# A change to a kernel

A Trainium2 kernel in raw Bass. Each change is traced through the code before it is run; then its result is given, and at the end why.

## The inputs

From the reference program:

~~~python
kernel_name = 'mk_gnn_preln_d2_gnn_r64_27f813'
~~~

The reference program's inputs, by name, type and shape:

~~~text
x: float32 [256, 1024]
src: int32 [8448]
dst: int32 [8448]
edge_weight: float32 [8448]
L0_gnn_W_hh: float32 [2048, 1024]
L0_gnn_b_hh: float32 [1024]
L0_gnn_W_oo: float32 [2048, 1024]
L0_gnn_b_oo: float32 [1024]
L0_gnn_W_ho: float32 [2048, 1024]
L0_gnn_b_ho: float32 [1024]
L0_gnn_W_a: float32 [1024, 1]
L0_gnn_b_a: float32 [1]
L0_gnn_W_hn: float32 [2048, 1024]
L0_gnn_b_hn: float32 [1024]
L0_gnn_W_on: float32 [2048, 1024]
L0_gnn_b_on: float32 [1024]
L1_gnn_bias: float32 [1024]
~~~

## The kernel

This version passes the check below. Parts that the changes do not touch are left out, as marked.

~~~python
import concourse.bass as bass
from concourse import mybir
from contextlib import ExitStack
P = 128
N = 256
NT = N // P
D = 1024
KC = D // P
HALF = 512
E = 8448
ET = E // P
NH = 64
GT = 6
OO_TILES = 5
HO0 = 1 + OO_TILES
HO_TILES = ET - HO0
PAIRS = HO_TILES // (2 * GT)
UNITS = 10
WSLOTS = 4
STEP = WSLOTS
RING = 3
NEG = -3.0e38
EPS = 1e-5
CAST = 1056
def gnn_block(nc, x, edge_ids, dst_row, edge_w, weights, bias_rows, b_oo, w_a, b_a, l1_bias, out):
    f32, f32r, bf16, i32 = mybir.dt.float32, mybir.dt.float32r, mybir.dt.bfloat16, mybir.dt.int32
    ALU = mybir.AluOpType
    ACT = mybir.ActivationFunctionType
    AX = mybir.AxisListType
    h_rows = nc.dram_tensor("h_rows", (N, D), f32, kind="Internal").ap()
    p_ho = nc.dram_tensor("p_ho", (N, D), f32, kind="Internal").ap()
    q_ho = nc.dram_tensor("q_ho", (N, D), f32, kind="Internal").ap()
    p_oo = nc.dram_tensor("p_oo", (N, D), f32, kind="Internal").ap()
    q_oo = nc.dram_tensor("q_oo", (N, D), f32, kind="Internal").ap()
    by_tile = lambda t: t.rearrange("(a p) d -> p a d", p=P)
    ctx = ExitStack()
    with ctx:
        sb = lambda name, shape, dt: ctx.enter_context(nc.sbuf_tensor(name, shape, dt))
        pb = lambda name, shape, dt: ctx.enter_context(nc.psum_tensor(name, shape, dt))
        sem = lambda name: ctx.enter_context(nc.semaphore(name))
        def shared(*makes):
            with ExitStack() as part:
                return [part.enter_context(nc.sbuf_tensor(*m)) for m in makes]
        _, hsh, hsl = shared(("t_low", [P, 2, NT, D], f32), ("hsh", [P, 2, KC, P], f32r),
                             ("hsl", [P, 2, KC, P], f32r))
        T = sb("T", [P, 4, NT, D], f32)
        AT, Wd, h2, h2T = shared(("AT", [P, NT, N], f32), ("Wd", [P, NT, N], f32), ("h2", [P, NT, N], f32),
                                 ("h2T", [P, NT, N], f32))
        W = sb("W", [P, WSLOTS, D], f32)
        Wh = sb("Wh", [P, WSLOTS, D], f32r)
        Wl = sb("Wl", [P, WSLOTS, D], f32r)
        xs = sb("xs", [P, NT, D], f32)
        h = sb("h", [P, NT, D], f32)
        hTh = sb("hTh", [P, KC, N], f32r)
        hTl = sb("hTl", [P, KC, N], f32r)
        G = sb("G", [P, GT, D], f32)
        wa = sb("wa", [P, D], f32)
        brep = sb("brep", [P, D], f32)
        brow = sb("brow", [4, D], f32)
        sel = sb("sel", [4, 4, P], f32)
        ids = sb("ids", [P, ET, 2], i32)
        idf = sb("idf", [P, ET, 2], f32)
        ew = sb("ew", [P, ET], f32)
        ewh = sb("ewh", [P, ET], f32r)
        ewl = sb("ewl", [P, ET], f32r)
        stage_p = sb("stage_p", [P, 2 * GT], i32)
        stage_q = sb("stage_q", [P, 2 * GT], i32)
        stage_h = sb("stage_h", [P, 2], i32)
        dstb = sb("dstb", [P, E], bf16)
        eqT = sb("eqT", [P, 2, NT, GT * P], bf16)
        negm = sb("negm", [P, NT, GT * P], bf16)
        masked = sb("masked", [P, NT, GT * P], bf16)
        ident = sb("ident", [P, P], f32)
        iota = sb("iota", [P, N], f32)
        pid = sb("pid", [P, NT], f32)
        zero = sb("zero", [P, HALF], bf16)
        bar = sb("bar", [P, 1], f32)
        st = sb("st", [P, NT, 2, 6], f32)
# ... lines 79 to 81 left out
        nb = sb("nb", [P, NT], f32)
# ... lines 83 to 91 left out
        exh = sb("exh", [P, GT], f32r)
        exl = sb("exl", [P, GT], f32r)
        ohd = sb("ohd", [P, RING, N], f32r)
        ohs = sb("ohs", [P, RING, N], bf16)
        R = sb("R", [P, RING, 4, N], f32r)
        A = sb("A", [P, NT, N], f32)
        den = sb("den", [P, NT], f32)
        psG = pb("psG", [P, 4, HALF], f32)
        psB = pb("psB", [P, 2, HALF], f32)
        psA = pb("psA", [P, NT, N], f32)
        psW = pb("psW", [P, NT, N], f32)
        psM = psB[:, 0, GT // 2 * P:GT // 2 * P + 3 * GT]
        rowsB = psB[:, :, 0:GT // 2 * P]
        s_x, s_ids, s_ew, s_wa, s_small, s_dstb = map(sem, ("x_in", "ids_in", "ew_in", "wa_in", "small_in", "dstb_in"))
        s_w = [sem(f"w_in{i}") for i in range(WSLOTS)]
        s_hi, s_lo, s_wused = sem("w_high_made"), sem("w_low_made"), sem("w_used")
        s_hTl, s_hsTl = sem("hT_low"), sem("hsT_low")
        s_ohs, s_prod = sem("src_onehot"), sem("src_products")
        s_lb = sem("l1_bias_in")
        s_const, s_pool = sem("const_made"), sem("pool_step")
        s_hst, s_hg = sem("h_stored"), [sem("hsrc_in"), sem("hdst_in")]
        s_tab = [sem("p_ho_stored"), sem("q_ho_stored"), sem("p_oo_stored"), sem("q_oo_stored")]
        s_gp = [sem(f"p_rows{i}") for i in range(GT)]
        s_gq = [sem(f"q_rows{i}") for i in range(GT)]
        s_claim = sem("slot_claimed")
        s_used = sem("rows_used")
        s_v, s_a, s_t = sem("vector_step"), sem("scalar_step"), sem("tensor_step")
        s_h, s_hT, s_hTc = sem("h_made"), sem("hT_made"), sem("hT_copied")
# ... lines 120 to 125 left out
        s_oh, s_ohu = sem("onehot_ready"), sem("onehot_used")
# ... lines 127 to 129 left out
        s_Wd, s_st2, s_sd2, s_nb2, s_h2 = sem("Wd_copied"), sem("var2"), sem("std2"), sem("norm2"), sem("h2_made")
        s_h2T, s_h2Tc, s_y, s_o, s_out = sem("h2T_made"), sem("h2T_copied"), sem("y_made"), sem("out_ready"), sem("out_stored")
        s_var, s_sd, s_nb = sem("var1"), sem("std1"), sem("norm1")
# ... lines 133 to 136 left out
        def _(sp):
            for t in range(NT):
                sp.dma_start(xs[:, t, :], by_tile(x)[:, t, :]).then_inc(s_x, 16)
            sp.dma_start(ids[:, :, :], edge_ids).then_inc(s_ids, 16)
            def load(v, s):
                row = (v * WSLOTS + s) * P
                sp.dma_start(W[:, s, :], weights[bass.ds(row, P), :]).then_inc(s_w[s], 16)
            for s in range(WSLOTS):
                load(0, s)
            sp.dma_start(ew[:, :], edge_w).then_inc(s_ew, 16)
            sp.dma_start(brow[:, :], bias_rows).then_inc(s_small, 16)
            sp.dma_start(bar[:, :], b_a.broadcast_to((P, 1))).then_inc(s_small, 16)
            for s in range(WSLOTS):
                sp.wait_ge(s_lo, s + 1)
                load(1, s)
            sp.dma_start(wa[:, :], w_a.broadcast_to((P, D))).then_inc(s_wa, 16)
            sp.dma_start(brep[:, :], b_oo.broadcast_to((P, D))).then_inc(s_wa, 16)
            with sp.Fori(2, UNITS * KC // WSLOTS) as v:
                for s in range(WSLOTS):
                    sp.wait_ge(s_lo, v * WSLOTS + s + 1 - WSLOTS)
                    load(v, s)
            sp.wait_ge(s_boo, NT)
            sp.dma_start(brep[:, :], l1_bias.broadcast_to((P, D))).then_inc(s_lb, 16)
            for t in range(NT):
                sp.wait_ge(s_o, t + 1)
                sp.dma_start(by_tile(out)[:, t, :], xs[:, t, :]).then_inc(s_out, 16)
            sp.wait_ge(s_out, 16 * NT)
        @block.gpsimd
        def _(pool):
            nc.gpsimd.memset(ident[:, :], 0.0).then_inc(s_pool, 1)
            nc.gpsimd.memset(sel[:, :, :], 0.0).then_inc(s_pool, 1)
            nc.gpsimd.memset(zero[:, :], 0.0)
            nc.gpsimd.memset(epst[:, :], EPS)
# ... lines 170 to 183 left out
            nc.gpsimd.tensor_copy(stage_q[:, :], ids[:, HO0:HO0 + 2 * GT, 1])
            nc.gpsimd.tensor_copy(idf[:, :, :], ids[:, :, :]).then_inc(s_pool, 1)
            pool.wait_ge(s_pool, 3)
            pool.wait_ge(s_hst, 16)
            for c in range(2):
                nc.gpsimd.indirect_dma_start(out=G[:, c, :], out_offset=None, in_=h_rows,
                                             in_offset=bass.IndirectOffsetOnAxis(ap=stage_h[:, c:c + 1], axis=0)
                                             ).then_inc(s_hg[c], 16)
            for c in range(E // CAST):
                pool.dma_start(dstb[:, c * CAST:(c + 1) * CAST],
                               dst_row[:, c * CAST:(c + 1) * CAST].broadcast_to((P, CAST))).then_inc(s_dstb, 16)
            def p_rows(n, slot, table, j):
                nc.gpsimd.indirect_dma_start(out=G[:, slot, :], out_offset=None, in_=table,
                                             in_offset=bass.IndirectOffsetOnAxis(ap=stage_p[:, j:j + 1], axis=0)
                                             ).then_inc(s_gp[slot], 16)
            def q_rows(lap, slot, table, j):
                pool.wait_ge(s_gp[slot], 16 * (lap + 1))
                pool.sem_inc(s_claim, 1)
                nc.gpsimd.indirect_dma_start(out=G[:, slot, :], out_offset=None, in_=table,
                                             in_offset=bass.IndirectOffsetOnAxis(ap=stage_q[:, j:j + 1], axis=0),
                                             compute_op=ALU.add).then_inc(s_gq[slot], 16)
            LAG = 3
            def stage(dst_tile, i, col, count, tile0):
                nc.gpsimd.tensor_copy(dst_tile[:, 0:count], ids[:, bass.ds(tile0, count), col])
            def pair(i, first, last):
                n0 = 2 * GT * i
                for j in range(2 * GT):
                    slot = j % GT
                    if not (first and j < GT):
                        pool.wait_ge(s_used, n0 + j + 1 - GT)
                        pool.sem_inc(s_claim, 1)
                    if first and j == 0:
                        pool.wait_ge(s_tab[0], 16)
                        pool.wait_ge(s_hsT, 4)
                    p_rows(n0 + j, slot, p_ho, j)
                    if j == LAG - 1 and not first:
                        for k in range(GT):
                            pool.wait_ge(s_gq[k], 16 * 2 * i)
                        pool.sem_inc(s_claim, 1)
                        nc.gpsimd.tensor_copy(stage_q[:, :], ids[:, bass.ds(HO0 + n0, 2 * GT), 1]
                                              ).then_inc(s_pool, 1)
                        pool.wait_ge(s_pool, 3 + 2 * i)
                        pool.sem_inc(s_claim, 1)
                    if j >= LAG:
                        if first and j == LAG:
                            pool.wait_ge(s_tab[1], 16)
                        k = j - LAG
                        q_rows(2 * i + k // GT, k % GT, q_ho, k)
                for k in range(2 * GT - LAG, 2 * GT):
                    q_rows(2 * i + k // GT, k % GT, q_ho, k)
                if not last:
                    nc.gpsimd.tensor_copy(stage_p[:, :], ids[:, bass.ds(HO0 + n0 + 2 * GT, 2 * GT), 0]
                                          ).then_inc(s_pool, 1)
                    pool.wait_ge(s_pool, 4 + 2 * i)
                    pool.sem_inc(s_claim, 1)
            pair(0, True, False)
            with pool.Fori(1, PAIRS - 1) as i:
                pair(i, False, False)
            pair(PAIRS - 1, False, True)
            nc.gpsimd.tensor_copy(stage_p[:, 0:OO_TILES], ids[:, 1:HO0, 0]).then_inc(s_pool, 1)
            for k in range(GT):
                pool.wait_ge(s_gq[k], 16 * 2 * PAIRS)
            nc.gpsimd.tensor_copy(stage_q[:, 0:OO_TILES], ids[:, 1:HO0, 1]).then_inc(s_pool, 1)
            pool.wait_ge(s_pool, 3 + 2 * (PAIRS - 1) + 2)
            pool.wait_ge(s_tab[2], 16)
            pool.wait_ge(s_tab[3], 16)
            for j in range(OO_TILES):
                pool.wait_ge(s_used, HO_TILES + j + 1 - GT)
                p_rows(HO_TILES + j, j, p_oo, j)
            for j in range(OO_TILES):
                q_rows(2 * PAIRS, j, q_oo, j)
        @block.scalar
        def _(act):
            steps = [0]
            def done(ins):
                steps[0] += 1
                ins.then_inc(s_a, 1)
                act.wait_ge(s_a, steps[0])
# ... lines 262 to 270 left out
            def high(q, slot, lap, first=False):
                act.wait_ge(s_w[slot], 16 * (lap + 1))
                if not first:
                    act.wait_ge(s_wused, q - WSLOTS + 1)
                nc.scalar.copy(Wh[:, slot, :], W[:, slot, :]).then_inc(s_hi, 1)
            def highs(q0, q1):
                for q in range(q0, q1):
                    high(q, q % WSLOTS, q // WSLOTS, first=q < WSLOTS)
            def evac(u, banks):
                act.wait_ge(s_wused, KC * (u + 1))
                for dst, src in banks:
                    nc.scalar.copy(dst, src).then_inc(s_evac, 1)
            def banks_to(tile):
                return [(tile[:, b // 2, b % 2 * HALF:(b % 2 + 1) * HALF], psG[:, b, :]) for b in range(4)]
# ... lines 285 to 302 left out
            act.wait_ge(s_evac, 8)
            act.dma_start(by_tile(q_ho), T[:, 1, :, :]).then_inc(s_tab[1], 16)
            highs(2 * KC + 3, 4 * KC)
            def exps(g):
                act.wait_ge(s_ed, g + 1)
                nc.scalar.activation(ex[:, :], ed[:, :], ACT.Exp).then_inc(s_ex, 1)
            def products(g, tile0):
                for k in range(GT):
                    act.wait_ge(s_ohs, g * GT + k + 1)
                    col = bass.ds(tile0 + k, 1)
                    for q, val in ((1, exl[:, k:k + 1]), (2, ewh[:, col]), (3, ewl[:, col])):
                        last = nc.scalar.activation(R[:, k % RING, q, :], ohs[:, k % RING, :], ACT.Copy,
                                                    scale=val.bitcast(f32))
                    last.then_inc(s_prod, 1)
            def step(g, q0, tile0):
                for s in range(STEP):
                    high(q0 + s, s, g + 2 * STEP)
                exps(g)
                products(g, tile0)
            step(0, 4 * KC, HO0)
            step(1, 4 * KC + STEP, HO0 + GT)
            act.wait_ge(s_tab[0], 16)
            act.wait_ge(s_tab[1], 16)
            evac(4, banks_to(T[:, 0, :, :]))
            with act.Fori(1, PAIRS - 1) as j:
                for r in range(2):
                    step(2 * j + r, (2 * j + r) * STEP + 4 * KC, HO0 + (2 * j + r) * GT)
                act.wait_ge(s_wused, KC * (j + 5))
                for b in range(4):
                    nc.scalar.copy(T[:, bass.ds(j, 1), b // 2, b % 2 * HALF:(b % 2 + 1) * HALF].rearrange("p a d -> p (a d)"),
                                   psG[:, b, :]).then_inc(s_evac, 1)
            act.dma_start(by_tile(p_oo), T[:, 0, :, :]).then_inc(s_tab[2], 16)
            act.wait_ge(s_boo, NT)
            act.dma_start(by_tile(q_oo), T[:, 1, :, :]).then_inc(s_tab[3], 16)
            g = 2 * PAIRS - 2
            highs(8 * KC, 8 * KC + 6)
            exps(g)
            highs(8 * KC + 6, 9 * KC)
            products(g, HO0 + g * GT)
            act.wait_ge(s_hst, 16)
            evac(8, [(h[0:NH, 0, b * HALF:(b + 1) * HALF], psG[0:NH, b, :]) for b in range(2)])
            highs(9 * KC, 9 * KC + 6)
            exps(g + 1)
            highs(9 * KC + 6, 10 * KC)
            products(g + 1, HO0 + (g + 1) * GT)
            evac(9, [(h[NH:P, 0, b * HALF:(b + 1) * HALF], psG[NH:P, b, :]) for b in range(2)]
                 + banks_to(h)[2:])
            exps(g + 2)
            products(g + 2, 0)
            for j in range(NT):
                act.wait_ge(s_AT, j + 1)
                nc.scalar.copy(AT[:, j, :], psB[:, j, 0:N]).then_inc(s_ATc, 1)
            act.wait_ge(s_ohu, GT * (2 * PAIRS + 1))
            nc.scalar.copy(Wd[:, :, :], psW[:, :, :]).then_inc(s_Wd, 1)
            for t in range(NT):
                act.wait_ge(s_st2, t + 1)
                nc.scalar.activation(sd[:, t:t + 1], mv[:, t, 1:2], ACT.Sqrt, bias=epst[:, 0:1]).then_inc(s_sd2, 1)
                act.wait_ge(s_nb2, t + 1)
                nc.scalar.activation(h2[:, t, :], xs[:, t, 0:N], ACT.Relu, bias=nb[:, t:t + 1],
                                     scale=rs[:, t:t + 1]).then_inc(s_h2, 1)
            for t in range(NT):
                act.wait_ge(s_h2T, t + 1)
# ... lines 365 to 367 left out
        def _(dve):
            steps = [0]
            def chain(ins):
                steps[0] += 1
                ins.then_inc(s_v, 1)
                dve.wait_ge(s_v, steps[0])
            def norm(t, var_sem, sd_sem, nb_sem, count):
                for b in range(2):
                    chain(nc.vector.bn_stats(st[:, t, b, :], xs[:, t, b * HALF:(b + 1) * HALF]))
                nc.vector.bn_aggr(mv[:, t, :], st[:, t, :, :].rearrange("p b s -> p (b s)")).then_inc(var_sem, 1)
            for t in range(NT):
                dve.wait_ge(s_x, 16 * NT)
                norm(t, s_var, None, None, 0)
            dve.wait_ge(s_sd, 1)
            chain(nc.vector.reciprocal(rs[:, :], sd[:, :]))
            nc.vector.scalar_tensor_tensor(out=nb[:, :], in0=mv[:, :, 0], scalar=-1.0, in1=rs[:, :],
                                           op0=ALU.mult, op1=ALU.mult).then_inc(s_nb, 1)
            def low(q, slot):
                dve.wait_ge(s_hi, q + 1)
                nc.vector.tensor_tensor(Wl[:, slot, :], W[:, slot, :], Wh[:, slot, :].bitcast(f32), ALU.subtract
                                        ).then_inc(s_lo, 1)
            def lows(q0, q1):
                for q in range(q0, q1):
                    low(q, q % WSLOTS)
# ... lines 392 to 408 left out
            dve.wait_ge(s_pool, 3)
            dve.wait_ge(s_dstb, E // CAST * 16)
            CH = 13
            def rows(g, par, k0, k1, hh=False):
                for k in range(k0, k1):
                    slot = k
                    dve.wait_ge(s_gq[slot], 16 * (g + 1))
                    nc.vector.scalar_tensor_tensor(out=G[:, slot, :], in0=G[:, slot, :], scalar=0.0, in1=wa[:, :],
                                                   op0=ALU.max, op1=ALU.mult, accum_out=lg[:, par, k:k + 1]
                                                   ).then_inc(s_used, 1)
            def logits(g, par, n_used):
                dve.wait_ge(s_used, n_used)
                nc.vector.tensor_scalar(lg[:, par, :], lg[:, par, :], bar[:, 0:1], None, ALU.add).then_inc(s_lg, 1)
            def post1(g, par, base, tile0):
                for c in range(NT):
                    dve_in = dstb[:, bass.ds(tile0 * P, GT * P)]
                    nc.vector.tensor_scalar(eqT[:, par, c, :], dve_in, pid[:, c:c + 1], None, ALU.is_equal
                                            ).then_inc(s_ind, 1)
                    nc.vector.tensor_scalar(negm[:, c, :], dve_in, pid[:, c:c + 1], NEG, ALU.not_equal, ALU.mult
                                            ).then_inc(s_v, 1)
                dve.wait_ge(s_v, base + 2)
                dve.wait_ge(s_bc, g + 1)
                dve.sem_inc(s_rowsok, 1)
                for c in range(NT):
                    nc.vector.tensor_tensor_reduce(
                        out=masked[:, c, :].rearrange("p (a e) -> p a e", a=2), in0=rowsB,
                        in1=negm[:, c, :].rearrange("p (a e) -> p a e", a=2), scale=1.0,
                        scalar=mx[:, 1 - par, c:c + 1], op0=ALU.add, op1=ALU.max,
                        accum_out=mx[:, par, c:c + 1]).then_inc(s_v, 1)
                dve.wait_ge(s_v, base + 4)
                nc.vector.tensor_tensor(ed[:, GT:GT + NT], mx[:, 1 - par, :], mx[:, par, :], ALU.subtract
                                        ).then_inc(s_v, 1)
                nc.vector.tensor_copy(msp[:, :, 0], mx[:, par, :]).then_inc(s_v, 1)
                dve.wait_ge(s_v, base + 6)
                nc.vector.tensor_tensor(mres[:, 0, :], mx[:, par, :], msp[:, :, 0], ALU.subtract).then_inc(s_v, 1)
                dve.wait_ge(s_v, base + 7)
                nc.vector.tensor_copy(msp[:, :, 1], mres[:, 0, :]).then_inc(s_v, 1)
                dve.wait_ge(s_v, base + 8)
                nc.vector.tensor_tensor(mres[:, 1, :], mres[:, 0, :], msp[:, :, 1], ALU.subtract).then_inc(s_v, 1)
                dve.wait_ge(s_v, base + 9)
                nc.vector.tensor_copy(msp[:, :, 2], mres[:, 1, :]).then_inc(s_m, 1)
            def post2(g, par, base):
                dve.wait_ge(s_mg, g + 1)
                nc.vector.tensor_reduce(mg[:, :], psM.rearrange("p (t s) -> p t s", s=3), AX.X, ALU.add
                                        ).then_inc(s_v, 1)
                dve.wait_ge(s_v, base + 10)
                nc.vector.tensor_tensor(ed[:, 0:GT], lg[:, par, :], mg[:, :], ALU.subtract).then_inc(s_ed, 1)
                dve.wait_ge(s_ex, g + 1)
                nc.vector.tensor_copy(exh[:, :], ex[:, 0:GT]).then_inc(s_v, 1)
                dve.wait_ge(s_v, base + 11)
                nc.vector.tensor_tensor(exl[:, :], ex[:, 0:GT], exh[:, :].bitcast(f32), ALU.subtract
                                        ).then_inc(s_v, 1)
                dve.wait_ge(s_v, base + 12)
            def post3(g, tile0, first):
                for k in range(GT):
                    r = k % RING
                    if not (first and k < RING):
                        dve.wait_ge(s_ohu, g * GT + k + 1 - RING)
                    col = bass.ds(tile0 + k, 1)
                    srcs = idf[:, col, 0]
                    nc.vector.tensor_scalar(ohs[:, r, :], iota[:, :], srcs, None, ALU.is_equal).then_inc(s_ohs, 1)
                    nc.vector.tensor_scalar(ohd[:, r, :], iota[:, :], idf[:, col, 1], None, ALU.is_equal)
                    nc.vector.tensor_scalar(R[:, r, 0, :], iota[:, :], srcs, exh[:, k:k + 1].bitcast(f32),
                                            ALU.is_equal, ALU.mult).then_inc(s_oh, 1)
            def post4(g, base):
                dve.wait_ge(s_ohu, GT * (g + 1))
                for c in range(NT):
                    last = nc.vector.scalar_tensor_tensor(out=A[:, c, :], in0=A[:, c, :],
                                                          scalar=ex[:, GT + c:GT + c + 1], in1=psA[:, c, :],
                                                          op0=ALU.mult, op1=ALU.add)
                last.then_inc(s_acc, 1)
            base0 = steps[0]
            def vbase(g):
                return base0 + g * (CH - 1)
            def step(g, par, first=False, chunks=STEP, tail=False):
                q0 = 4 * KC + g * STEP
                tile0 = HO0 + g * GT
                for k in range(2):
                    if chunks:
                        low(q0 + k, k)
                    rows(g + 1, 1 - par, k, k + 1)
                if not first:
                    dve.wait_ge(s_acc, g)
                post1(g, par, vbase(g), tile0)
                low(q0 + 2, 2)
                rows(g + 1, 1 - par, 2, 4)
                post2(g, par, vbase(g))
                low(q0 + 3, 3)
                rows(g + 1, 1 - par, 4, 5)
                post3(g, tile0, first)
                rows(g + 1, 1 - par, 5, 6)
                logits(g + 1, 1 - par, (g + 2) * GT)
                post4(g, 0)
            for k in range(GT):
                lows(2 * KC + 3 * k - (1 if k == GT - 1 else 0) * 0, min(2 * KC + 3 * k + 3, 4 * KC))
                rows(0, 0, k, k + 1)
            logits(0, 0, GT)
            dve.wait_ge(s_wused, KC * 4)
            nc.vector.scalar_tensor_tensor(out=psG[:, 0:2, :].rearrange("p b d -> p (b d)"),
                                           in0=psG[:, 0:2, :].rearrange("p b d -> p (b d)"), scalar=0.0,
                                           in1=wa[:, :], op0=ALU.max, op1=ALU.mult,
                                           accum_out=lg0[:, 0:1]).then_inc(s_hh, 1)
            step(0, 0, first=True)
            step(1, 1)
            with dve.Fori(1, PAIRS - 1) as j:
                step(2 * j, 0)
                step(2 * j + 1, 1)
            dve.wait_ge(s_evac, 8 + 4 * 2)
            for t in range(NT):
                nc.vector.tensor_tensor(T[:, 1, t, :], T[:, 1, t, :], brep[:, :], ALU.add).then_inc(s_boo, 1)
            g = 2 * PAIRS - 2
            tile0 = HO0 + g * GT
            lows(8 * KC, 8 * KC + 2)
            rows(g + 1, 1, 0, 1)
            lows(8 * KC + 2, 8 * KC + 4)
            rows(g + 1, 1, 1, 2)
            dve.wait_ge(s_acc, g)
            post1(g, 0, vbase(g), tile0)
            lows(8 * KC + 4, 8 * KC + 6)
            rows(g + 1, 1, 2, 4)
            post2(g, 0, vbase(g))
            lows(8 * KC + 6, 9 * KC)
            rows(g + 1, 1, 4, 5)
            post3(g, tile0, False)
            rows(g + 1, 1, 5, 6)
            logits(g + 1, 1, (g + 2) * GT)
            post4(g, 0)
            g = 2 * PAIRS - 1
            tile0 = HO0 + g * GT
            def oo_rows(j0, j1):
                for j in range(j0, j1):
                    dve.wait_ge(s_gq[j], 16 * (2 * PAIRS + 1))
                    nc.vector.scalar_tensor_tensor(out=G[:, j, :], in0=G[:, j, :], scalar=0.0, in1=wa[:, :],
                                                   op0=ALU.max, op1=ALU.mult, accum_out=lg[:, 0, j + 1:j + 2]
                                                   ).then_inc(s_used, 1)
            nc.vector.tensor_copy(lg[:, 0, 0:1], lg0[:, :]).then_inc(s_used, 1)
            lows(9 * KC, 9 * KC + 2)
            oo_rows(0, 1)
# ... lines 547 to 559 left out
            dve.wait_ge(s_acc, g)
            post1(g, 0, vbase(g), 0)
            post2(g, 0, vbase(g))
            post3(g, 0, False)
            post4(g, 0)
            steps[0] = vbase(g + 1)
            dve.wait_ge(s_acc, g + 1)
            chain(nc.vector.tensor_reduce(den[:, :], A[:, :, :], AX.X, ALU.add))
            chain(nc.vector.tensor_scalar(den[:, :], den[:, :], 0.5, None, ALU.max))
            chain(nc.vector.reciprocal(den[:, :], den[:, :]))
            dve.wait_ge(s_evac, 8 + 4 * 4 + 6)
            for t in range(NT):
                dve.wait_ge(s_up, t + 1)
                prod = psG[:, 2 * t:2 * t + 2, :].rearrange("p b d -> p (b d)")
                chain(nc.vector.scalar_tensor_tensor(out=G[:, t, :], in0=prod, scalar=den[:, t:t + 1],
                                                     in1=h[:, t, :], op0=ALU.mult, op1=ALU.add))
                chain(nc.vector.scalar_tensor_tensor(out=xs[:, t, :], in0=G[:, t, :], scalar=0.0, in1=xs[:, t, :],
                                                     op0=ALU.max, op1=ALU.add))
                norm(t, s_st2, None, None, 0)
            for t in range(NT):
                dve.wait_ge(s_sd2, t + 1)
                chain(nc.vector.reciprocal(rs[:, t:t + 1], sd[:, t:t + 1]))
                nc.vector.scalar_tensor_tensor(out=nb[:, t:t + 1], in0=mv[:, t, 0:1], scalar=-1.0,
                                               in1=rs[:, t:t + 1], op0=ALU.mult, op1=ALU.mult).then_inc(s_nb2, 1)
            dve.wait_ge(s_lb, 16)
            for t in range(NT):
                dve.wait_ge(s_h2, t + 1)
                chain(nc.vector.tensor_tensor(xs[:, t, :], xs[:, t, :], brep[:, :], ALU.add))
            for t in range(NT):
                dve.wait_ge(s_y, t + 1)
                nc.vector.tensor_tensor(xs[:, t, 0:N], xs[:, t, 0:N], (psA, psW)[t][:, 0, :], ALU.add).then_inc(s_o, 1)
        @block.tensor
        def _(pe):
            pe.wait_ge(s_const, 1)
# ... lines 594 to 613 left out
            def bias(row, tiles):
                for _, _, bank in tiles:
                    for half in range(2):
                        nc.tensor.matmul(psG[:, bank + half, :], sel[:, row, :],
                                         brow[:, half * HALF:(half + 1) * HALF], start=True, stop=False)
# ... lines 619 to 622 left out
            for r in range(4):
# ... lines 624 to 626 left out
                    pe.wait_ge(s_hsTl, r - 1)
                for q in range(4):
                    k = 4 * (r % 2) + q
                    last = nc.tensor.transpose(psB[:, r % 2, q * P:(q + 1) * P], G[:, r // 2, k * P:(k + 1) * P],
                                               ident[:, :])
                last.then_inc(s_hsT, 1)
            pe.wait_ge(s_small, 32)
            pe.wait_ge(s_evac, 4)
# ... lines 635 to 645 left out
            def spread(g, par):
                pe.wait_ge(s_lg, g + 1)
                for k in range(GT):
                    a, q = divmod(k, GT // 2)
                    last = nc.tensor.matmul(psB[:, a, q * P:(q + 1) * P],
                                            lg[:, par, k:k + 1].broadcast_to((P, P)), ident[:, :],
                                            start=True, stop=True)
                last.then_inc(s_bc, 1)
# ... lines 654 to 675 left out
            def step(g, par, k0, first=False):
                q = 4 * KC + g * STEP
                spread(g, par)
                chunk(q, k0, nodes)
                chunk(q + 1, k0 + 1, nodes)
                edge_max(g, par)
                chunk(q + 2, k0 + 2, nodes)
                sums(g, first)
                chunk(q + 3, k0 + 3, nodes)
# ... lines 685 to 741 left out
def kernel(**inputs):
# ... lines 743 to 746 left out
    D_ = 1024
# ... lines 748 to 765 left out
    aps = [nc.dram_tensor(k, v.shape, mybir.dt.from_np(v.dtype), kind="ExternalInput").ap() for k, v in arrays.items()]
    out = nc.dram_tensor("out", a["x"].shape, mybir.dt.float32, kind="ExternalOutput").ap()
# ... lines 768 to 770 left out
~~~

## The check

Each version is built for the chip and then run in the instruction-level simulator with its race detector on. The run must end, and the outputs must be finite and agree with the reference within bounds. A version can fail by a data race, a semaphore race, a deadlock, NaN or inf, wrong values, a read of memory that it has not written, or a refusal by the build. The simulator fills memory that was never written with NaN and refuses most reads of bytes that still belong to an earlier tile.

## Change 1, to the kernel above

~~~diff
--- before.py
+++ after.py
@@ -19,6 +19,7 @@
 WSLOTS = 4
 STEP = WSLOTS
 RING = 3
+SLOTS = 2 * GT
 NEG = -3.0e38
 EPS = 1e-5
 CAST = 1056
@@ -44,16 +45,15 @@
         _, hsh, hsl = shared(("t_low", [P, 2, NT, D], f32), ("hsh", [P, 2, KC, P], f32r),
                              ("hsl", [P, 2, KC, P], f32r))
         T = sb("T", [P, 4, NT, D], f32)
-        AT, Wd, h2, h2T = shared(("AT", [P, NT, N], f32), ("Wd", [P, NT, N], f32), ("h2", [P, NT, N], f32),
-                                 ("h2T", [P, NT, N], f32))
+        AT, Wd, h2, h2T, x1 = shared(("AT", [P, NT, N], f32), ("Wd", [P, NT, N], f32), ("h2", [P, NT, N], f32),
+                                     ("h2T", [P, NT, N], f32), ("x1", [P, NT, D], f32))
         W = sb("W", [P, WSLOTS, D], f32)
         Wh = sb("Wh", [P, WSLOTS, D], f32r)
         Wl = sb("Wl", [P, WSLOTS, D], f32r)
-        xs = sb("xs", [P, NT, D], f32)
-        h = sb("h", [P, NT, D], f32)
         hTh = sb("hTh", [P, KC, N], f32r)
         hTl = sb("hTl", [P, KC, N], f32r)
-        G = sb("G", [P, GT, D], f32)
+        xs, h = shared(("xs", [P, NT, D], f32), ("h", [P, NT, D], f32))
+        G = sb("G", [P, SLOTS, D], f32)
         wa = sb("wa", [P, D], f32)
         brep = sb("brep", [P, D], f32)
         brow = sb("brow", [4, D], f32)
@@ -69,7 +69,6 @@
         dstb = sb("dstb", [P, E], bf16)
         eqT = sb("eqT", [P, 2, NT, GT * P], bf16)
         negm = sb("negm", [P, NT, GT * P], bf16)
-        masked = sb("masked", [P, NT, GT * P], bf16)
         ident = sb("ident", [P, P], f32)
         iota = sb("iota", [P, N], f32)
         pid = sb("pid", [P, NT], f32)
@@ -111,8 +110,8 @@
         s_const, s_pool = sem("const_made"), sem("pool_step")
         s_hst, s_hg = sem("h_stored"), [sem("hsrc_in"), sem("hdst_in")]
         s_tab = [sem("p_ho_stored"), sem("q_ho_stored"), sem("p_oo_stored"), sem("q_oo_stored")]
-        s_gp = [sem(f"p_rows{i}") for i in range(GT)]
-        s_gq = [sem(f"q_rows{i}") for i in range(GT)]
+        s_gp = [sem(f"p_rows{i}") for i in range(SLOTS)]
+        s_gq = [sem(f"q_rows{i}") for i in range(SLOTS)]
         s_claim = sem("slot_claimed")
         s_used = sem("rows_used")
         s_v, s_a, s_t = sem("vector_step"), sem("scalar_step"), sem("tensor_step")
@@ -157,9 +156,11 @@
                     load(v, s)
             sp.wait_ge(s_boo, NT)
             sp.dma_start(brep[:, :], l1_bias.broadcast_to((P, D))).then_inc(s_lb, 16)
+            sp.wait_ge(s_lo, UNITS * KC)
+            sp.dma_start(x1[:, :, :], by_tile(x)).then_inc(s_lb, 16)
             for t in range(NT):
                 sp.wait_ge(s_o, t + 1)
-                sp.dma_start(by_tile(out)[:, t, :], xs[:, t, :]).then_inc(s_out, 16)
+                sp.dma_start(by_tile(out)[:, t, :], x1[:, t, :]).then_inc(s_out, 16)
             sp.wait_ge(s_out, 16 * NT)
         @block.gpsimd
         def _(pool):
@@ -186,53 +187,51 @@
             pool.wait_ge(s_pool, 3)
             pool.wait_ge(s_hst, 16)
             for c in range(2):
-                nc.gpsimd.indirect_dma_start(out=G[:, c, :], out_offset=None, in_=h_rows,
+                nc.gpsimd.indirect_dma_start(out=G[:, SLOTS - 2 + c, :], out_offset=None, in_=h_rows,
                                              in_offset=bass.IndirectOffsetOnAxis(ap=stage_h[:, c:c + 1], axis=0)
                                              ).then_inc(s_hg[c], 16)
             for c in range(E // CAST):
                 pool.dma_start(dstb[:, c * CAST:(c + 1) * CAST],
                                dst_row[:, c * CAST:(c + 1) * CAST].broadcast_to((P, CAST))).then_inc(s_dstb, 16)
-            def p_rows(n, slot, table, j):
+            def p_rows(slot, table):
                 nc.gpsimd.indirect_dma_start(out=G[:, slot, :], out_offset=None, in_=table,
-                                             in_offset=bass.IndirectOffsetOnAxis(ap=stage_p[:, j:j + 1], axis=0)
+                                             in_offset=bass.IndirectOffsetOnAxis(ap=stage_p[:, slot:slot + 1], axis=0)
                                              ).then_inc(s_gp[slot], 16)
-            def q_rows(lap, slot, table, j):
+            def q_rows(lap, slot, table):
                 pool.wait_ge(s_gp[slot], 16 * (lap + 1))
                 pool.sem_inc(s_claim, 1)
                 nc.gpsimd.indirect_dma_start(out=G[:, slot, :], out_offset=None, in_=table,
-                                             in_offset=bass.IndirectOffsetOnAxis(ap=stage_q[:, j:j + 1], axis=0),
+                                             in_offset=bass.IndirectOffsetOnAxis(ap=stage_q[:, slot:slot + 1], axis=0),
                                              compute_op=ALU.add).then_inc(s_gq[slot], 16)
             LAG = 3
-            def stage(dst_tile, i, col, count, tile0):
-                nc.gpsimd.tensor_copy(dst_tile[:, 0:count], ids[:, bass.ds(tile0, count), col])
             def pair(i, first, last):
-                n0 = 2 * GT * i
-                for j in range(2 * GT):
-                    slot = j % GT
-                    if not (first and j < GT):
-                        pool.wait_ge(s_used, n0 + j + 1 - GT)
+                n0 = SLOTS * i
+                for j in range(SLOTS):
+                    if not first:
+                        pool.wait_ge(s_used, n0 + j + 1 - SLOTS)
                         pool.sem_inc(s_claim, 1)
-                    if first and j == 0:
+                    elif j == 0:
                         pool.wait_ge(s_tab[0], 16)
+                        pool.wait_ge(s_hT, 4)
+                    elif j == SLOTS - 2:
                         pool.wait_ge(s_hsT, 4)
-                    p_rows(n0 + j, slot, p_ho, j)
+                    p_rows(j, p_ho)
                     if j == LAG - 1 and not first:
-                        for k in range(GT):
-                            pool.wait_ge(s_gq[k], 16 * 2 * i)
+                        for k in range(SLOTS):
+                            pool.wait_ge(s_gq[k], 16 * i)
                         pool.sem_inc(s_claim, 1)
-                        nc.gpsimd.tensor_copy(stage_q[:, :], ids[:, bass.ds(HO0 + n0, 2 * GT), 1]
+                        nc.gpsimd.tensor_copy(stage_q[:, :], ids[:, bass.ds(HO0 + n0, SLOTS), 1]
                                               ).then_inc(s_pool, 1)
                         pool.wait_ge(s_pool, 3 + 2 * i)
                         pool.sem_inc(s_claim, 1)
                     if j >= LAG:
                         if first and j == LAG:
                             pool.wait_ge(s_tab[1], 16)
-                        k = j - LAG
-                        q_rows(2 * i + k // GT, k % GT, q_ho, k)
-                for k in range(2 * GT - LAG, 2 * GT):
-                    q_rows(2 * i + k // GT, k % GT, q_ho, k)
+                        q_rows(i, j - LAG, q_ho)
+                for k in range(SLOTS - LAG, SLOTS):
+                    q_rows(i, k, q_ho)
                 if not last:
-                    nc.gpsimd.tensor_copy(stage_p[:, :], ids[:, bass.ds(HO0 + n0 + 2 * GT, 2 * GT), 0]
+                    nc.gpsimd.tensor_copy(stage_p[:, :], ids[:, bass.ds(HO0 + n0 + SLOTS, SLOTS), 0]
                                           ).then_inc(s_pool, 1)
                     pool.wait_ge(s_pool, 4 + 2 * i)
                     pool.sem_inc(s_claim, 1)
@@ -241,17 +240,17 @@
                 pair(i, False, False)
             pair(PAIRS - 1, False, True)
             nc.gpsimd.tensor_copy(stage_p[:, 0:OO_TILES], ids[:, 1:HO0, 0]).then_inc(s_pool, 1)
-            for k in range(GT):
-                pool.wait_ge(s_gq[k], 16 * 2 * PAIRS)
+            for k in range(SLOTS):
+                pool.wait_ge(s_gq[k], 16 * PAIRS)
             nc.gpsimd.tensor_copy(stage_q[:, 0:OO_TILES], ids[:, 1:HO0, 1]).then_inc(s_pool, 1)
             pool.wait_ge(s_pool, 3 + 2 * (PAIRS - 1) + 2)
             pool.wait_ge(s_tab[2], 16)
             pool.wait_ge(s_tab[3], 16)
             for j in range(OO_TILES):
-                pool.wait_ge(s_used, HO_TILES + j + 1 - GT)
-                p_rows(HO_TILES + j, j, p_oo, j)
+                pool.wait_ge(s_used, HO_TILES + j + 1 - SLOTS)
+                p_rows(j, p_oo)
             for j in range(OO_TILES):
-                q_rows(2 * PAIRS, j, q_oo, j)
+                q_rows(PAIRS, j, q_oo)
         @block.scalar
         def _(act):
             steps = [0]
@@ -306,27 +305,30 @@
             def exps(g):
                 act.wait_ge(s_ed, g + 1)
                 nc.scalar.activation(ex[:, :], ed[:, :], ACT.Exp).then_inc(s_ex, 1)
-            def products(g, tile0):
+            def products(g, tile0, parts=(0, 1, 2, 3)):
                 for k in range(GT):
                     act.wait_ge(s_ohs, g * GT + k + 1)
                     col = bass.ds(tile0 + k, 1)
-                    for q, val in ((1, exl[:, k:k + 1]), (2, ewh[:, col]), (3, ewl[:, col])):
+                    for q in parts:
+                        val = (exh[:, k:k + 1], exl[:, k:k + 1], ewh[:, col], ewl[:, col])[q]
                         last = nc.scalar.activation(R[:, k % RING, q, :], ohs[:, k % RING, :], ACT.Copy,
                                                     scale=val.bitcast(f32))
                     last.then_inc(s_prod, 1)
             def step(g, q0, tile0):
-                for s in range(STEP):
-                    high(q0 + s, s, g + 2 * STEP)
                 exps(g)
+                for s in range(STEP - 1):
+                    high(q0 + s, s, g + 2 * STEP + 1)
                 products(g, tile0)
-            step(0, 4 * KC, HO0)
-            step(1, 4 * KC + STEP, HO0 + GT)
+                high(q0 + STEP - 1, STEP - 1, g + 2 * STEP + 1)
+            highs(4 * KC, 4 * KC + STEP)
+            step(0, 4 * KC + STEP, HO0)
+            step(1, 4 * KC + 2 * STEP, HO0 + GT)
             act.wait_ge(s_tab[0], 16)
             act.wait_ge(s_tab[1], 16)
             evac(4, banks_to(T[:, 0, :, :]))
             with act.Fori(1, PAIRS - 1) as j:
                 for r in range(2):
-                    step(2 * j + r, (2 * j + r) * STEP + 4 * KC, HO0 + (2 * j + r) * GT)
+                    step(2 * j + r, (2 * j + r + 1) * STEP + 4 * KC, HO0 + (2 * j + r) * GT)
                 act.wait_ge(s_wused, KC * (j + 5))
                 for b in range(4):
                     nc.scalar.copy(T[:, bass.ds(j, 1), b // 2, b % 2 * HALF:(b % 2 + 1) * HALF].rearrange("p a d -> p (a d)"),
@@ -335,20 +337,20 @@
             act.wait_ge(s_boo, NT)
             act.dma_start(by_tile(q_oo), T[:, 1, :, :]).then_inc(s_tab[3], 16)
             g = 2 * PAIRS - 2
-            highs(8 * KC, 8 * KC + 6)
+            highs(8 * KC + STEP, 8 * KC + 6)
             exps(g)
             highs(8 * KC + 6, 9 * KC)
             products(g, HO0 + g * GT)
-            act.wait_ge(s_hst, 16)
-            evac(8, [(h[0:NH, 0, b * HALF:(b + 1) * HALF], psG[0:NH, b, :]) for b in range(2)])
+            act.wait_ge(s_tab[2], 16)
+            evac(8, [(T[0:NH, 0, 0, b * HALF:(b + 1) * HALF], psG[0:NH, b, :]) for b in range(2)])
             highs(9 * KC, 9 * KC + 6)
             exps(g + 1)
             highs(9 * KC + 6, 10 * KC)
             products(g + 1, HO0 + (g + 1) * GT)
-            evac(9, [(h[NH:P, 0, b * HALF:(b + 1) * HALF], psG[NH:P, b, :]) for b in range(2)]
-                 + banks_to(h)[2:])
+            evac(9, [(T[NH:P, 0, 0, b * HALF:(b + 1) * HALF], psG[NH:P, b, :]) for b in range(2)]
+                 + banks_to(T[:, 0, :, :])[2:])
             exps(g + 2)
-            products(g + 2, 0)
+            products(g + 2, 0, parts=(2, 3))
             for j in range(NT):
                 act.wait_ge(s_AT, j + 1)
                 nc.scalar.copy(AT[:, j, :], psB[:, j, 0:N]).then_inc(s_ATc, 1)
@@ -358,7 +360,7 @@
                 act.wait_ge(s_st2, t + 1)
                 nc.scalar.activation(sd[:, t:t + 1], mv[:, t, 1:2], ACT.Sqrt, bias=epst[:, 0:1]).then_inc(s_sd2, 1)
                 act.wait_ge(s_nb2, t + 1)
-                nc.scalar.activation(h2[:, t, :], xs[:, t, 0:N], ACT.Relu, bias=nb[:, t:t + 1],
+                nc.scalar.activation(h2[:, t, :], x1[:, t, 0:N], ACT.Relu, bias=nb[:, t:t + 1],
                                      scale=rs[:, t:t + 1]).then_inc(s_h2, 1)
             for t in range(NT):
                 act.wait_ge(s_h2T, t + 1)
@@ -371,13 +373,13 @@
                 steps[0] += 1
                 ins.then_inc(s_v, 1)
                 dve.wait_ge(s_v, steps[0])
-            def norm(t, var_sem, sd_sem, nb_sem, count):
+            def norm(rows, t, var_sem):
                 for b in range(2):
-                    chain(nc.vector.bn_stats(st[:, t, b, :], xs[:, t, b * HALF:(b + 1) * HALF]))
+                    chain(nc.vector.bn_stats(st[:, t, b, :], rows[:, t, b * HALF:(b + 1) * HALF]))
                 nc.vector.bn_aggr(mv[:, t, :], st[:, t, :, :].rearrange("p b s -> p (b s)")).then_inc(var_sem, 1)
             for t in range(NT):
                 dve.wait_ge(s_x, 16 * NT)
-                norm(t, s_var, None, None, 0)
+                norm(xs, t, s_var)
             dve.wait_ge(s_sd, 1)
             chain(nc.vector.reciprocal(rs[:, :], sd[:, :]))
             nc.vector.scalar_tensor_tensor(out=nb[:, :], in0=mv[:, :, 0], scalar=-1.0, in1=rs[:, :],
@@ -409,10 +411,10 @@
             dve.wait_ge(s_pool, 3)
             dve.wait_ge(s_dstb, E // CAST * 16)
             CH = 13
-            def rows(g, par, k0, k1, hh=False):
+            def rows(lap, par, k0, k1):
                 for k in range(k0, k1):
-                    slot = k
-                    dve.wait_ge(s_gq[slot], 16 * (g + 1))
+                    slot = par * GT + k
+                    dve.wait_ge(s_gq[slot], 16 * (lap + 1))
                     nc.vector.scalar_tensor_tensor(out=G[:, slot, :], in0=G[:, slot, :], scalar=0.0, in1=wa[:, :],
                                                    op0=ALU.max, op1=ALU.mult, accum_out=lg[:, par, k:k + 1]
                                                    ).then_inc(s_used, 1)
@@ -431,7 +433,7 @@
                 dve.sem_inc(s_rowsok, 1)
                 for c in range(NT):
                     nc.vector.tensor_tensor_reduce(
-                        out=masked[:, c, :].rearrange("p (a e) -> p a e", a=2), in0=rowsB,
+                        out=negm[:, c, :].rearrange("p (a e) -> p a e", a=2), in0=rowsB,
                         in1=negm[:, c, :].rearrange("p (a e) -> p a e", a=2), scale=1.0,
                         scalar=mx[:, 1 - par, c:c + 1], op0=ALU.add, op1=ALU.max,
                         accum_out=mx[:, par, c:c + 1]).then_inc(s_v, 1)
@@ -459,17 +461,20 @@
                 nc.vector.tensor_tensor(exl[:, :], ex[:, 0:GT], exh[:, :].bitcast(f32), ALU.subtract
                                         ).then_inc(s_v, 1)
                 dve.wait_ge(s_v, base + 12)
-            def post3(g, tile0, first):
+            def post3(g, tile0, first, parts=()):
                 for k in range(GT):
                     r = k % RING
                     if not (first and k < RING):
                         dve.wait_ge(s_ohu, g * GT + k + 1 - RING)
                     col = bass.ds(tile0 + k, 1)
-                    srcs = idf[:, col, 0]
-                    nc.vector.tensor_scalar(ohs[:, r, :], iota[:, :], srcs, None, ALU.is_equal).then_inc(s_ohs, 1)
-                    nc.vector.tensor_scalar(ohd[:, r, :], iota[:, :], idf[:, col, 1], None, ALU.is_equal)
-                    nc.vector.tensor_scalar(R[:, r, 0, :], iota[:, :], srcs, exh[:, k:k + 1].bitcast(f32),
-                                            ALU.is_equal, ALU.mult).then_inc(s_oh, 1)
+                    nc.vector.tensor_scalar(ohs[:, r, :], iota[:, :], idf[:, col, 0], None, ALU.is_equal
+                                            ).then_inc(s_ohs, 1)
+                    for q in parts:
+                        val = (exh[:, k:k + 1], exl[:, k:k + 1])[q]
+                        nc.vector.tensor_scalar(R[:, r, q, :], iota[:, :], idf[:, col, 0], val.bitcast(f32),
+                                                ALU.is_equal, ALU.mult)
+                    nc.vector.tensor_scalar(ohd[:, r, :], iota[:, :], idf[:, col, 1], None, ALU.is_equal
+                                            ).then_inc(s_oh, 1)
             def post4(g, base):
                 dve.wait_ge(s_ohu, GT * (g + 1))
                 for c in range(NT):
@@ -480,27 +485,27 @@
             base0 = steps[0]
             def vbase(g):
                 return base0 + g * (CH - 1)
-            def step(g, par, first=False, chunks=STEP, tail=False):
+            def step(g, j, par, first=False):
                 q0 = 4 * KC + g * STEP
                 tile0 = HO0 + g * GT
+                nxt = (j + par, 1 - par)
                 for k in range(2):
-                    if chunks:
-                        low(q0 + k, k)
-                    rows(g + 1, 1 - par, k, k + 1)
+                    low(q0 + k, k)
+                    rows(*nxt, k, k + 1)
                 if not first:
                     dve.wait_ge(s_acc, g)
                 post1(g, par, vbase(g), tile0)
                 low(q0 + 2, 2)
-                rows(g + 1, 1 - par, 2, 4)
+                rows(*nxt, 2, 4)
                 post2(g, par, vbase(g))
                 low(q0 + 3, 3)
-                rows(g + 1, 1 - par, 4, 5)
+                rows(*nxt, 4, 5)
                 post3(g, tile0, first)
-                rows(g + 1, 1 - par, 5, 6)
+                rows(*nxt, 5, 6)
                 logits(g + 1, 1 - par, (g + 2) * GT)
                 post4(g, 0)
             for k in range(GT):
-                lows(2 * KC + 3 * k - (1 if k == GT - 1 else 0) * 0, min(2 * KC + 3 * k + 3, 4 * KC))
+                lows(2 * KC + 3 * k, min(2 * KC + 3 * k + 3, 4 * KC))
                 rows(0, 0, k, k + 1)
             logits(0, 0, GT)
             dve.wait_ge(s_wused, KC * 4)
@@ -508,36 +513,36 @@
                                            in0=psG[:, 0:2, :].rearrange("p b d -> p (b d)"), scalar=0.0,
                                            in1=wa[:, :], op0=ALU.max, op1=ALU.mult,
                                            accum_out=lg0[:, 0:1]).then_inc(s_hh, 1)
-            step(0, 0, first=True)
-            step(1, 1)
+            step(0, 0, 0, first=True)
+            step(1, 0, 1)
             with dve.Fori(1, PAIRS - 1) as j:
-                step(2 * j, 0)
-                step(2 * j + 1, 1)
+                step(2 * j, j, 0)
+                step(2 * j + 1, j, 1)
             dve.wait_ge(s_evac, 8 + 4 * 2)
             for t in range(NT):
                 nc.vector.tensor_tensor(T[:, 1, t, :], T[:, 1, t, :], brep[:, :], ALU.add).then_inc(s_boo, 1)
             g = 2 * PAIRS - 2
             tile0 = HO0 + g * GT
             lows(8 * KC, 8 * KC + 2)
-            rows(g + 1, 1, 0, 1)
+            rows(PAIRS - 1, 1, 0, 1)
             lows(8 * KC + 2, 8 * KC + 4)
-            rows(g + 1, 1, 1, 2)
+            rows(PAIRS - 1, 1, 1, 2)
             dve.wait_ge(s_acc, g)
             post1(g, 0, vbase(g), tile0)
             lows(8 * KC + 4, 8 * KC + 6)
-            rows(g + 1, 1, 2, 4)
+            rows(PAIRS - 1, 1, 2, 4)
             post2(g, 0, vbase(g))
             lows(8 * KC + 6, 9 * KC)
-            rows(g + 1, 1, 4, 5)
+            rows(PAIRS - 1, 1, 4, 5)
             post3(g, tile0, False)
-            rows(g + 1, 1, 5, 6)
+            rows(PAIRS - 1, 1, 5, 6)
             logits(g + 1, 1, (g + 2) * GT)
             post4(g, 0)
             g = 2 * PAIRS - 1
             tile0 = HO0 + g * GT
             def oo_rows(j0, j1):
                 for j in range(j0, j1):
-                    dve.wait_ge(s_gq[j], 16 * (2 * PAIRS + 1))
+                    dve.wait_ge(s_gq[j], 16 * (PAIRS + 1))
                     nc.vector.scalar_tensor_tensor(out=G[:, j, :], in0=G[:, j, :], scalar=0.0, in1=wa[:, :],
                                                    op0=ALU.max, op1=ALU.mult, accum_out=lg[:, 0, j + 1:j + 2]
                                                    ).then_inc(s_used, 1)
@@ -560,7 +565,7 @@
             dve.wait_ge(s_acc, g)
             post1(g, 0, vbase(g), 0)
             post2(g, 0, vbase(g))
-            post3(g, 0, False)
+            post3(g, 0, False, parts=(0, 1))
             post4(g, 0)
             steps[0] = vbase(g + 1)
             dve.wait_ge(s_acc, g + 1)
@@ -568,26 +573,26 @@
             chain(nc.vector.tensor_scalar(den[:, :], den[:, :], 0.5, None, ALU.max))
             chain(nc.vector.reciprocal(den[:, :], den[:, :]))
             dve.wait_ge(s_evac, 8 + 4 * 4 + 6)
+            dve.wait_ge(s_lb, 32)
             for t in range(NT):
                 dve.wait_ge(s_up, t + 1)
                 prod = psG[:, 2 * t:2 * t + 2, :].rearrange("p b d -> p (b d)")
                 chain(nc.vector.scalar_tensor_tensor(out=G[:, t, :], in0=prod, scalar=den[:, t:t + 1],
-                                                     in1=h[:, t, :], op0=ALU.mult, op1=ALU.add))
-                chain(nc.vector.scalar_tensor_tensor(out=xs[:, t, :], in0=G[:, t, :], scalar=0.0, in1=xs[:, t, :],
+                                                     in1=T[:, 0, t, :], op0=ALU.mult, op1=ALU.add))
+                chain(nc.vector.scalar_tensor_tensor(out=x1[:, t, :], in0=G[:, t, :], scalar=0.0, in1=x1[:, t, :],
                                                      op0=ALU.max, op1=ALU.add))
-                norm(t, s_st2, None, None, 0)
+                norm(x1, t, s_st2)
             for t in range(NT):
                 dve.wait_ge(s_sd2, t + 1)
                 chain(nc.vector.reciprocal(rs[:, t:t + 1], sd[:, t:t + 1]))
                 nc.vector.scalar_tensor_tensor(out=nb[:, t:t + 1], in0=mv[:, t, 0:1], scalar=-1.0,
                                                in1=rs[:, t:t + 1], op0=ALU.mult, op1=ALU.mult).then_inc(s_nb2, 1)
-            dve.wait_ge(s_lb, 16)
             for t in range(NT):
                 dve.wait_ge(s_h2, t + 1)
-                chain(nc.vector.tensor_tensor(xs[:, t, :], xs[:, t, :], brep[:, :], ALU.add))
+                chain(nc.vector.tensor_tensor(x1[:, t, :], x1[:, t, :], brep[:, :], ALU.add))
             for t in range(NT):
                 dve.wait_ge(s_y, t + 1)
-                nc.vector.tensor_tensor(xs[:, t, 0:N], xs[:, t, 0:N], (psA, psW)[t][:, 0, :], ALU.add).then_inc(s_o, 1)
+                nc.vector.tensor_tensor(x1[:, t, 0:N], x1[:, t, 0:N], (psA, psW)[t][:, 0, :], ALU.add).then_inc(s_o, 1)
         @block.tensor
         def _(pe):
             pe.wait_ge(s_const, 1)
@@ -627,7 +632,7 @@
                     pe.wait_ge(s_hsTl, r - 1)
                 for q in range(4):
                     k = 4 * (r % 2) + q
-                    last = nc.tensor.transpose(psB[:, r % 2, q * P:(q + 1) * P], G[:, r // 2, k * P:(k + 1) * P],
+                    last = nc.tensor.transpose(psB[:, r % 2, q * P:(q + 1) * P], G[:, SLOTS - 2 + r // 2, k * P:(k + 1) * P],
                                                ident[:, :])
                 last.then_inc(s_hsT, 1)
             pe.wait_ge(s_small, 32)
~~~

### Trace

1. Hunks in order.
- `SLOTS = 2 * GT` is 12.
- `x1` joins the `shared` group that lies under `W`. `xs, h` become a shared group under `G`, and `G` grows from 6 to 12 rows. `masked` is gone.
- `s_gp` and `s_gq` become 12 each.
- SP waits `s_lo` 80, loads `x1` on `s_lb`, and stores `x1`.
- Pool: the head gathers go to slots 10 and 11, laps are counted per pair, and the first-pair waits change.
- ScalarE: `products` takes over `R[.., 0, ..]`, the `high` calls move one step ahead, and units 8 and 9 evacuate into `T[:, 0]`.
- VectorE: `norm` takes its source, `rows` takes a lap, the masked output goes to `negm`, `post3` changes, and the tail uses `x1` and `T`.
- TensorE: the head transposes read slots 10 and 11.

2. Does it fit? Bytes per partition: T 32768, W/Wh/Wl 49152 (81920), hTh/hTl 16384 (98304), G 49152 (147456), wa/brep/brow 12288 (159744), sel 2048 (161792), ids/idf 1056 (162848), ew/ewh/ewl 792 (163640), stages 104 (163744), dstb 16896 (180640), eqT 6144 (186784), negm 3072 (189856), ident 512, iota 1024, zero 1024 (192416), small ones about 116, exh/exl 48, ohd 3072, ohs 1536, R 12288, A 2048, den 8: about 211532. The Trainium skill's SBUF page leaves about 208 KiB, which is 212992. The unprinted tensors (`mv`, `sd`, `rs`, `epst`, `lg`, `lg0`, `mx`, `msp`, `mres`, `mg`, `ed`, `ex`) hold about 230 bytes by their indexing. The sum is near 211760, and rounding two dozen small ones up to 32 bytes adds some 500. It fits with little room.

3. Overlays. `xs` covers G slots 0-1 and `h` covers slots 2-3. `AT, Wd, h2, h2T` take 8192 bytes, which is W slots 0-1. `x1` takes the next 8192, which is W slots 2-3.

4. Can the first gathers hit live `xs` or `h`? `h` is read by the store and by the transposes. Pool passed `pool.wait_ge(s_hst, 16)` and at j=0 waits `s_tab[0]` 16 and `s_hT` 4. A stored p_ho needs unit 0 over all K, so every transpose of `h` has been done, and `xs` was read to make `h`. The increments of `s_hT` are left out. 8 chunks by 256 columns is four banks of 512, which agrees with 4. Later readers of `xs` and `h`: the final adds now use `x1` and `T[:, 0]`, and `h2` uses `x1`. No printed one remains.

5. Slots 10 and 11: the gather writes `SLOTS - 2 + c`, TensorE reads `SLOTS - 2 + r // 2`, and Pool waits `s_hsT` 4 at j=10, before p_rows(10). Those transposes depend on nothing in slots 0-9, so no cycle forms.

6. Gather laps. Pair 1: j=0 waits `s_used` 1, j=11 waits 12. Pair 4: n0=48, j=0 waits 37, which is tile 36 in slot 0. VectorE consumes in tile order with slot `par * GT + k`, so the count names the right slot. Step(0,0,0): nxt=(0,1), slots 6-11 at 16. Step(1,0,1): nxt=(1,0), slots 0-5 at 32. Step(7,3,1): nxt=(4,0), 80. The tail uses (4,1), 80. The oo rows wait 96, five laps and one more. The oo gathers wait `s_used` 60+j-11, so 49..53, tiles 48..52 in slots 0..4. Right.

7. Index staging. `stage_p` is rewritten after q_rows(11) has waited `s_gp[11]`, and every earlier slot was waited too. `stage_q` is rewritten after all twelve `s_gq` reach 16*i. `s_pool`: 3, pair 0 gives 4, pair 1 gives 5 and 6, pair 4 gives 11, then 13; the waits are 4, 5, 6, 11, 13. They agree.

8. Do the earlier `high` calls deadlock? `highs(32, 36)` comes first. Step 0 then does q=36,37,38 with lap 9 and waits `s_wused` 33, 34, 35. TensorE does chunks 32 and 33 before edge_max, and 34 before `sums`. VectorE has done lows 32, 33 and 34 before `post2`, so SP's loads can go. None needs `products(0)`. High 39 comes after products(0) and needs chunk 35, which comes after sums(0), and low 35, which precedes post3. At step 1, low 39 follows post2(1), whose exps(1) follows high 39. Middle step 4: q=52..55, lap 13. Step 7: q=64..67, lap 16; the tail starts at `8 * KC + STEP` = 68. No chunk is skipped or doubled.

9. Does running `high` ahead of `evac` free psG too soon? High 40..43 now precede evac(4). If TensorE held off unit 5 only through `s_lo`, its writes could meet the evacuation. The bias matmuls with `start=True` read no W data, and the printed setup has `pe.wait_ge(s_evac, 4)`, so an explicit wait is indicated. The loop's own wait is in left-out lines. Not decided by print.

10. `R[.., 0, ..]` moved to ScalarE. `exh` is complete before `s_ohs`, since VectorE waits `base + 12`. It is overwritten only after `s_ex` of the next group, behind the products in ScalarE's FIFO. `s_oh` now follows `ohd`. If `sums` read part 0 before waiting `s_prod` there would be a race; its waits are left out. For the last group VectorE writes parts 0 and 1 and ScalarE parts 2 and 3, disjoint. Reuse of the ring is held by `s_ohu`, and VectorE's own R writes precede the `ohd` increment in strict FIFO.

11. `out=negm` equals `in1` element for element, one PSUM input, bf16 in SBUF. The next write to negm comes after `base + 4`. No later reader wants the mask, as post1 rebuilds it.

12. T[:, 0]: p_oo's store reads it, and `act.wait_ge(s_tab[2], 16)` stands before evac(8). Unit 8 gives 2 and unit 9 gives 2+2, so `s_evac` ends at 8+16+6=30, VectorE's wait. Rows 0-63 and 64-127 of tile 0 and all of tile 1 are written before `in1=T[:, 0, t, :]`.

13. x1: `s_lo` 80 means every low is done, and each low waited for its high, so W slots 2-3 have no reader or load left. `s_lb` carries two DMAs, and its only printed wait is 32, the full total, covering brep too. ScalarE reads x1 after `s_nb2`, VectorE adds after `s_h2`, and SP stores after `s_o`. Nothing before the load waits on SP's later work.

14. Weighing: every printed count and overlay closes. The riskiest new access is the first p_rows into slots 0-3 over `xs` and `h`, closed by `pool.wait_ge(s_tab[0], 16)` with `s_hst` and `s_hT`. What stays open are TensorE's unprinted waits on `s_evac` and `s_prod`, with a race as the likely form if either is missing. The forecast is a pass.

Verdict before the run: it passes the check (chance of passing: 80 in 100).

### Result

The version passed the check.

## Why change 1 passed

A near version failed with a data race:

~~~text
RaceCondition: Single-core race (core 0)
WRITE(G) without proper synchronization with prior op READ(G) which is PE instruction #114, but this WRITE is only synchronized with PE instructions through #113. The current op is SDMA packets on SWDGE queue 0 (qPoolDynamic) engines 0,1,2,3,4,5,6,7,8,9,10,11,12,13,14,15 (#10 on engine 0).
Prior Instruction I-2449 :  PE Matmult wait:S[hsrc_in]>=16 out=[dt.float32@psB_set:[[1024, 128], [1, 128]]] in=[dt.float32@ident_set:[[128, 128], [1, 128]], dt.float32@G_set:[[12288, 128], [1, 128]]] start_tensor_calc=True stop_tensor_calc=True is_transpose=True tile_size=(128, 128) tile_position=(0, 0) 
[cut]
~~~

From that version to this one:

~~~diff
--- before.py
+++ after.py
@@ -633,5 +633,5 @@
                 for q in range(4):
                     k = 4 * (r % 2) + q
-                    last = nc.tensor.transpose(psB[:, r % 2, q * P:(q + 1) * P], G[:, r // 2, k * P:(k + 1) * P],
+                    last = nc.tensor.transpose(psB[:, r % 2, q * P:(q + 1) * P], G[:, SLOTS - 2 + r // 2, k * P:(k + 1) * P],
                                                ident[:, :])
                 last.then_inc(s_hsT, 1)
~~~

The break nearest to hand is the pairing of the two head gathers with their reader. Pool now writes them to `G[:, SLOTS - 2 + c, :]`, rows 10 and 11. It holds back only `p_rows(10)` and what Pool issues after it, with `elif j == SLOTS - 2:` and `pool.wait_ge(s_hsT, 4)`. For slot 0 the first pair waits `s_tab[0]` 16 and `s_hT` 4, and neither counts the head transposes. TensorE must therefore read `G[:, SLOTS - 2 + r // 2, ...]`, and it does.

The near version differs in that operand alone: `G[:, r // 2, ...]`, slots 0 and 1. The message gives a SWDGE WRITE(G), ordered only through PE instruction #113, against PE read #114. That read is a transpose with `wait:S[hsrc_in]>=16`, so it is the first head transpose, at r=0, reading slot 0. The write is likely `p_rows(0)`; the message does not name its source line. The same operand would also take bytes of `xs`, which lies under slots 0 and 1, in place of the gathered rows.

The deciding rule comes from code and message: a wait placed at slot 10 protects only reads of slots 10 and 11. The space sum, the lap counts and the `x1` overlay also close.

On a chip. No chip run of this version is shown, and a pass in the simulator leaves that open.

The trace in hindsight. The forecast was right. Step 5 decided it: write, read and wait all name slots 10 and 11. Step 4 closed the reuse of `xs` and `h` under slots 0 to 3, partly on the left-out increments of `s_hT`. Step 14 ranked that access riskiest; the near run broke at step 5's pair instead.

Recounted: 211532 bytes in step 2, gather waits 80 and 96, `s_pool` 13, `s_evac` 30, highs 36 to 67 before the tail at 68.

Steps 9 and 10 rested on left-out TensorE waits on `s_evac` and `s_prod`. The pass settles both for the simulator only.

To carry over. When a scratch gather moves to other slots of a shared ring and its reuse wait moves to a later loop trip, check that every reader names the new slots. The earlier slots have lost that wait.
